# A change to a kernel

A Trainium2 kernel in raw Bass. Each change is traced through the code before it is run; then its result is given, and at the end why.

## The inputs

From the reference program:

~~~python
kernel_name = 'mk_dlrm_tower_d1_rec_r8_75e179'
~~~

The reference program's inputs, by name, type and shape:

~~~text
dense_ctx: float32 [2048, 16]
ids: int32 [2048, 40]
tbl_0: float32 [12500, 32]
tbl_1: float32 [125000, 32]
tbl_2: float32 [1000, 32]
tbl_3: float32 [1000, 32]
tbl_4: float32 [1250, 32]
tbl_5: float32 [1250, 32]
tbl_6: float32 [125000, 32]
tbl_7: float32 [1250, 32]
tbl_8: float32 [1250, 32]
tbl_9: float32 [1250, 32]
tbl_10: float32 [1250, 32]
tbl_11: float32 [12500, 32]
tbl_12: float32 [1000, 32]
tbl_13: float32 [1250, 32]
tbl_14: float32 [125000, 32]
tbl_15: float32 [1250, 32]
tbl_16: float32 [1250, 32]
tbl_17: float32 [1000, 32]
tbl_18: float32 [1250, 32]
tbl_19: float32 [1000, 32]
tbl_20: float32 [12500, 32]
tbl_21: float32 [12500, 32]
tbl_22: float32 [125000, 32]
tbl_23: float32 [12500, 32]
tbl_24: float32 [1000, 32]
tbl_25: float32 [1250, 32]
tbl_26: float32 [1250, 32]
tbl_27: float32 [125000, 32]
tbl_28: float32 [125000, 32]
tbl_29: float32 [12500, 32]
tbl_30: float32 [125000, 32]
tbl_31: float32 [1250, 32]
tbl_32: float32 [1000, 32]
tbl_33: float32 [1000, 32]
tbl_34: float32 [1000, 32]
tbl_35: float32 [1000, 32]
tbl_36: float32 [1000, 32]
tbl_37: float32 [1000, 32]
tbl_38: float32 [1000, 32]
tbl_39: float32 [1000, 32]
W_top1: float32 [32, 512]
b_top1: float32 [512]
W_top2: float32 [512, 256]
b_top2: float32 [256]
W_top3: float32 [256, 1]
L0_rec_W: float32 [780, 32, 32]
L0_rec_dense_w: float32 [780, 16]
L0_rec_dense_b: float32 [16]
L0_rec_gamma: float32 [16]
L0_rec_beta: float32 [16]
~~~

## The kernel

This version passes the check below.

~~~python
import concourse.bass as bass
import concourse.mybir as mybir
from concourse.alu_op_type import AluOpType as ALU
from contextlib import ExitStack
F32 = mybir.dt.float32
F32R = mybir.dt.float32r
I32 = mybir.dt.int32
BF16 = mybir.dt.bfloat16
FP16 = mybir.dt.float16
ACT = mybir.ActivationFunctionType
AX = mybir.AxisListType
FIELDS, EMB, DENSE, BATCH = 40, 32, 16, 2048
LN_EPS = 1e-3
SLOTS = 4
GROUPS = FIELDS // SLOTS
CB = 256
BT = CB // 128
CHUNKS = BATCH // CB
GATHERS = SLOTS * BT
HID1, HID2 = 512, 256
M1, M2 = HID1 // 128, HID2 // 128
TILE = SLOTS * EMB
DIAG_B = 9 * EMB
PICK_STEPS = 1
PICKS = PICK_STEPS * SLOTS
PICK_ROWS = 1000
PICK_P = 125
PICK_V = PICK_ROWS // PICK_P
PARTS = 3
TILES = BATCH // 128
LEAD = 3
WSTAGE = 850
STAGE = 4 * WSTAGE
def position_order():
    return list(range(FIELDS))
def batches_of_chunk():
    out = []
    for step in range(GROUPS):
        q = GROUPS - 1 - step
        if step % 2:
            out.append(("diag", q, q, step))
        partners = list(range(step - LEAD)) + list(range(step + 1, min(step + LEAD, GROUPS - 1) + 1))
        out += [("full", q, GROUPS - 1 - other, step) for other in partners]
    return out
BATCHES = batches_of_chunk()
NB = len(BATCHES)
W_WIDTH = {"full": SLOTS * TILE, "diag": 2 * (TILE + DIAG_B)}
W_START = [sum(W_WIDTH[b[0]] for b in BATCHES[:n]) for n in range(NB + 1)]
W_COLS = W_START[-1]
PIECES = W_COLS // STAGE
assert PIECES * STAGE == W_COLS and NB == 50
DIAG_WINDOW = {1: 0, 2: 2, 3: 5}
DIAG_SOURCE = {1: 3, 2: 1, 3: 2}
def first_batch(step):
    return min([n for n, b in enumerate(BATCHES) if b[3] == step], default=None)
def last_batch(step):
    if step % 2 == 0:
        return first_batch(step + 1)
    return max(n for n, b in enumerate(BATCHES) if b[3] == step)
T_RING = 3
U_RING = 4
def slots_of_chunk(ring, swapped):
    turn, out = list(range(ring)), []
    for b in range(NB):
        out.append(turn.pop(1 if b in swapped else 0))
        turn.append(out[-1])
    assert turn == list(range(ring))
    return out
T_SLOT = slots_of_chunk(T_RING, (14, 30))
U_SLOT = slots_of_chunk(U_RING, (8, 19, 33, 44))
def slot_age(b, slots):
    return min(age for age in range(1, NB) if slots[(b - age) % NB] == slots[b])
PREP = {1: (None, None, None, None, 0, 1), 2: (None, None, 1, None, 4, 5), 3: (2, 2, 5, None, 7, 8),
        4: (6, 6, 9, 2, 11, 12), 5: (9, 9, 13, 6, 14, 16), 6: (13, 13, 17, 9, 19, 21),
        7: (17, 17, 21, 13, 24, 26), 8: (22, 22, 26, 18, 31, 33), 9: (27, 27, 31, 23, 37, 39),
        10: (34, 34, 38, 28, 44, 46), 11: (40, 40, 44, 35, None, None),
        12: (47, 47, None, 41, None, None), 13: (None, None, None, 48, None, None)}
HI, LO, AGAIN, COLS, STACK0, STACK1 = range(6)
MLP_KINDS = [("rows", 0)] + [("turn", 0)] + [("layer1", m) for m in range(0, M1, 2)] \
    + [("layer2", m) for m in range(2 * M2)] + [("layer3", 0)]
MLP_STEPS = len(MLP_KINDS)
MLP_AT = dict(zip((3, 20, 22, 25, 29, 32, 36, 40, 43), range(MLP_STEPS)))
HSUM_AT = 3
LN_OPS = 10
ROOT_OP = 5
LN_AT = {5 + n + (2 if n > ROOT_OP else 0): n for n in range(LN_OPS)}
ROOT_AT = 5 + ROOT_OP + 1
INDEX_SPLIT = (PICK_STEPS + GROUPS) // 2
PIECE_AFTER = {0: 0, 1: 1, 2: 2, 3: 3}
FIRST_PIECES = len(PIECE_AFTER)
assert len(MLP_AT) == MLP_STEPS and max(LN_AT) < 20
def groups_for_batches():
    out, latest = {}, -1
    for b, (kind, q, k, _) in enumerate(BATCHES):
        need = GROUPS - 1 - min(q if kind == "diag" else k, k)
        if need > latest:
            out[b] = latest = need
    return out
COLS_FOR = groups_for_batches()
def steps_at(b, what):
    return [step for step, at in sorted(PREP.items()) if at[what] == b]
def side_uses(with_mlp, with_next):
    out = []
    for b in range(NB):
        if with_mlp and b in MLP_AT:
            out.append(("mlp", MLP_AT[b]))
        out += [("stack", step, half) for half in (0, 1) for step in steps_at(b, STACK0 + half)
                if step < GROUPS or with_next]
        out += [("cols", step) for step in steps_at(b, COLS) if step < GROUPS or with_next]
    return out
def pick_field(t):
    return position_order()[SLOTS * (GROUPS - 1 - t // SLOTS) + t % SLOTS]
def pieces_before(b):
    return min(PIECES, -(-W_START[b + 1] // STAGE) + 1)
def tower(nc, ids, pick_ids, iota, scratch, dense_ctx, tables, w_pairs, dense_w, dense_b, gamma, beta, eye, group_sum,
          w1, b1, w2, b2, w3, out):
    order = position_order()
    ctx = ExitStack()
    with ctx:
        def sb(name, shape, dt=F32):
            return ctx.enter_context(nc.sbuf_tensor(name, shape, dt))
        def sem(name):
            return ctx.enter_context(nc.semaphore(name))
        w_stack = sb("w_stack", [128, W_COLS], F32R)
        w_raw = sb("w_raw", [128, 2, WSTAGE])
        w_high = sb("w_high", [128, WSTAGE], F32R)
        w_low = sb("w_low", [128, WSTAGE], F32R)
        dw = sb("dw", [128, NB * SLOTS, DENSE])
        index = sb("index", [128, (GROUPS - PICK_STEPS) * GATHERS], I32)
        x_rows = sb("x_rows", [128, GROUPS, BT, TILE])
        x_halves = sb("x_halves", [128, 2, BT * SLOTS, 2, 2, EMB])
        x_stack = sb("x_stack", [128, 2, SLOTS, CB], F32R)
        x_cols = sb("x_cols", [128, 2 * GROUPS, CB])
        u = sb("u", [128, U_RING, SLOTS, CB])
        ident = sb("ident", [128, 128])
        gsum = sb("gsum", [128, DENSE])
        ones = sb("ones", [1, 128])
        db_row = sb("db_row", [1, DENSE])
        gamma_b = sb("gamma_b", [128, DENSE])
        beta_b = sb("beta_b", [128, DENSE])
        w1_sb = sb("w1_sb", [2 * DENSE, HID1])
        w2_sb = sb("w2_sb", [128, M1, HID2])
        w3_sb = sb("w3_sb", [128, M2])
        b1_sb = sb("b1_sb", [128, M1])
        b2_sb = sb("b2_sb", [128, M2])
        h_sums = sb("h_sums", [128, CB])
        h_rows = sb("h_rows", [128, BT, DENSE])
        ln_sum = sb("ln_sum", [128, BT])
        ln_mean = sb("ln_mean", [128, BT])
        ln_cent = sb("ln_cent", [128, BT, DENSE])
        ln_sq = sb("ln_sq", [128, BT, DENSE])
        ln_var = sb("ln_var", [128, BT])
        ln_ve = sb("ln_ve", [128, BT])
        ln_root = sb("ln_root", [128, BT])
        ln_rstd = sb("ln_rstd", [128, BT])
        ln_z = sb("ln_z", [128, BT, DENSE])
        ln_g = sb("ln_g", [128, BT, DENSE])
        z_rows = sb("z_rows", [128, BT, 2 * DENSE])
        z_cols = sb("z_cols", [2 * DENSE, CB])
        hid = w_raw[:, :, :].rearrange("p a n -> p (a n)")
        hid1 = hid[:, 0:M1 * CB].rearrange("p (m n) -> p m n", m=M1)
        hid2 = hid[:, M1 * CB:(M1 + M2) * CB].rearrange("p (m n) -> p m n", m=M2)
        y_row = sb("y_row", [1, CB])
        iota_sb = sb("iota_sb", [128, PICK_V])
        pool_cols = x_cols[0:PICK_P, :, :].rearrange("p a n -> p (a n)")
        n_parts = PICKS * PICK_V * PARTS * EMB
        parts = pool_cols[:, 0:n_parts // 2].bitcast(BF16).rearrange("p (t v s e) -> p t v s e", t=PICKS, v=PICK_V, s=PARTS)
        pick_table = pool_cols[:, n_parts // 2:n_parts // 2 + PICKS * PICK_V * EMB].rearrange(
            "p (t v e) -> p t v e", t=PICKS, v=PICK_V)
        own_cols = x_cols[:, GROUPS:2 * GROUPS, :].rearrange("p a n -> p (a n)")
        picked = own_cols[:, 0:TILES * TILE].rearrange("p (t r e) -> p t r e", t=TILES, r=SLOTS)
        part_rest = own_cols[0:PICK_P, TILES * TILE:GROUPS * CB].rearrange("p (i v e) -> p i v e", i=2, v=PICK_V)
        assert n_parts // 2 + PICKS * PICK_V * EMB <= GROUPS * CB
        one_hot = [u[0:PICK_P, i, :, :].rearrange("p a n -> p (a n)").bitcast(BF16) for i in range(U_RING)]
        halves_flat = x_halves[:, :, :, :, :, :].rearrange("p s g a h e -> p (s g a h e)")
        pick_ids_sb = halves_flat[0:PICKS, 0:BATCH].bitcast(I32)
        wide_ids = [halves_flat[:, i * BATCH // 2:(i + 1) * BATCH // 2].bitcast(FP16) for i in range(2)]
        ids_r = w_stack[0:PICKS, W_COLS - BATCH:W_COLS]
        select_r = w_stack[0:PICKS, W_COLS - BATCH - PICKS * 128:W_COLS - BATCH].rearrange("k (t m) -> k t m", t=PICKS)
        assert BATCH + PICKS * 128 <= STAGE
        t_ps = ctx.enter_context(nc.psum_tensor("t_ps", [128, T_RING, SLOTS, CB], F32))
        side_ps = ctx.enter_context(nc.psum_tensor("side_ps", [128, 512], F32))
        h_ps = ctx.enter_context(nc.psum_tensor("h_ps", [128, 512], F32))
        picks_ps = t_ps[:, 0:2, :, :].rearrange("p a r n -> p (a r n)").rearrange("p (k n) -> p k n", k=4)
        picks_ps = picks_ps[:, :, 0:4 * PARTS * EMB].rearrange("p k (t s e) -> p k t s e", t=4, s=PARTS)
        wide_ps = t_ps[:, 2, :, :].rearrange("p r n -> p (r n)")
        index_hi, index_lo = sem("index_hi"), sem("index_lo")
        gathered = [sem(f"gathered{s}") for s in range(GROUPS)]
        staged = [sem(f"staged{i}") for i in range(2)]
        w_in = sem("w_in")
        dw_in, ident_in, mlp_in = sem("dw_in"), sem("ident_in"), sem("mlp_in")
        gather_turn = sem("gather_turn")
        pick_ids_in, tables_in, iota_in = sem("pick_ids_in"), sem("tables_in"), sem("iota_in")
        ids_ok, wide_mm, wide_ok = sem("ids_ok"), sem("wide_mm"), sem("wide_ok")
        part_h, part_hr, part_m, part_l = sem("part_h"), sem("part_hr"), sem("part_m"), sem("part_l")
        hot, hot_used, pick_high, pick_add, pick_sum = sem("hot"), sem("hot_used"), sem("pick_high"), sem("pick_add"), sem("pick_sum")
        stored = sem("stored")
        dense_in, y_out = sem("dense_in"), sem("y_out")
        w_hi, w_lo = sem("w_hi"), sem("w_lo")
        x_hi, x_lo, x_dup = sem("x_hi"), sem("x_lo"), sem("x_dup")
        cols_tp, stack_tp = sem("cols_tp"), sem("stack_tp")
        cols_ok, stack_ok = sem("cols_ok"), sem("stack_ok")
        t_ok, u_ok, summed = sem("t_ok"), sem("u_ok"), sem("summed")
        h_out = sem("h_out")
        memset_ok = sem("memset_ok")
        mlp_mm, mlp_act, ln_op, root = sem("mlp_mm"), sem("mlp_act"), sem("ln_op"), sem("root")
        block = ctx.enter_context(nc.Block())
        small = [(gsum[:, :], group_sum), (db_row[:, :], dense_b), (gamma_b[:, :], gamma.to_broadcast([128, DENSE])),
                 (beta_b[:, :], beta.to_broadcast([128, DENSE])), (w1_sb[:, :], w1),
                 (w2_sb[:, :, :], w2.rearrange("(k p) n -> p k n", p=128)),
                 (w3_sb[:, :], w3), (b1_sb[:, :], b1), (b2_sb[:, :], b2)]
        def batch_no(c, b):
            return c * NB + b + 1
        def group_no(c, step):
            return c * GROUPS + step + 1
        def stack_no(c, step, half):
            return 2 * (c * GROUPS + step) + half + 1
        def mlp_no(c, n):
            return c * MLP_STEPS + n + 1
        def first(c):
            return isinstance(c, int) and c == 0
        def rows_of(c, step):
            if first(c) and step < PICK_STEPS:
                return picked[:, 0:BT, :, :].rearrange("p b s e -> p b (s e)")
            return x_rows[:, step % GROUPS, :, :]
        def rows_in(c, step):
            return 16 * c if step < PICK_STEPS else 16 * (c + 1) * GATHERS
        @block.gpsimd
        def _(pool):
            def gather(c, step):
                if step == PICK_STEPS:
                    pool.wait_ge(index_hi, 16 * (c + 1))
                if step == INDEX_SPLIT:
                    pool.wait_ge(index_lo, 16 * (c + 1))
                if not isinstance(c, int):
                    pool.wait_ge(stack_tp, stack_no(c - 1, step, 1))
                    pool.sem_inc(gather_turn, 1)
                for r in range(SLOTS):
                    table = tables[order[SLOTS * (GROUPS - 1 - step) + r]]
                    for bt in range(BT):
                        n = (step - PICK_STEPS) * GATHERS + r * BT + bt
                        pool.indirect_dma_start(
                            x_rows[:, step, bt, r * EMB:(r + 1) * EMB], None, table,
                            bass.IndirectOffsetOnAxis(ap=index[:, n:n + 1], axis=0),
                        ).then_inc(gathered[step], 16)
            for step in range(PICK_STEPS, GROUPS):
                gather(0, step)
            with pool.Fori(1, CHUNKS) as c:
                for step in range(PICK_STEPS, GROUPS):
                    gather(c, step)
        @block.sync
        def _(sp):
            half = (INDEX_SPLIT - PICK_STEPS) * GATHERS
            def load_indices(c, lo):
                if not isinstance(c, int) or c > 0:
                    for step in range(INDEX_SPLIT, GROUPS) if lo else range(PICK_STEPS, INDEX_SPLIT):
                        sp.wait_ge(gathered[step], rows_in(c - 1, step))
                src = ids[bass.ds(c, 1)].rearrange("a p n -> p (a n)")
                part = slice(half, None) if lo else slice(0, half)
                sp.dma_start(index[:, part], src[:, part]).then_inc(index_lo if lo else index_hi, 16)
            def load_piece(n):
                sp.dma_start(w_raw[:, n % 2, :], w_pairs[n]).then_inc(staged[n % 2], 16)
            def copy_piece(n):
                sp.wait_ge(w_lo, n + 1)
                if n == PIECES - 1:
                    sp.wait_ge(wide_ok, 4 * PICKS)
                for quarter in range(4):
                    at = n * STAGE + quarter * WSTAGE
                    for part in range(4):
                        half_of = w_high if part < 2 else w_low
                        sp.dma_start(w_stack[part * EMB:(part + 1) * EMB, at:at + WSTAGE].bitcast(F32),
                                     half_of[quarter * EMB:(quarter + 1) * EMB, :].bitcast(F32)).then_inc(w_in, 16)
                if n + 2 < PIECES:
                    load_piece(n + 2)
            def load_picked(c):
                sp.wait_ge(stack_tp, stack_no(c - 1, 0, 1))
                sp.dma_start(x_rows[:, 0, :, :].rearrange("p b n -> p (b n)"),
                             scratch[bass.ds(c, 1)].rearrange("a p n -> p (a n)")).then_inc(gathered[0], 16)
            load_indices(0, 0)
            sp.dma_start(pick_ids_sb, pick_ids).then_inc(pick_ids_in, 16)
            sp.dma_start(ident[:, :], eye).then_inc(ident_in, 16)
            for t in range(PICKS):
                sp.dma_start(pick_table[:, t], tables[pick_field(t)].rearrange("(p v) e -> p v e", v=PICK_V))\
                  .then_inc(tables_in, 16)
                if t == 0:
                    sp.dma_start(iota_sb[:, :], iota).then_inc(iota_in, 16)
            load_indices(0, 1)
            load_piece(0)
            load_piece(1)
            for s in range(SLOTS):
                sp.dma_start(dw[s * EMB:(s + 1) * EMB, :, :],
                             dense_w[s:s + 1].to_broadcast([EMB, NB * SLOTS, DENSE])).then_inc(dw_in, 16)
            for n in range(FIRST_PIECES):
                copy_piece(n)
                if n == 2:
                    load_indices(1, 0)
            sp.wait_ge(pick_sum, 2 * PICKS)
            sp.dma_start(scratch.rearrange("c p n -> p c n"),
                         picked.rearrange("p (c b) r e -> p c (b r e)", b=BT)).then_inc(stored, 16)
            copy_piece(FIRST_PIECES)
            sp.wait_ge(stored, 16)
            load_picked(1)
            load_indices(1, 1)
            for n in range(FIRST_PIECES + 1, PIECES):
                copy_piece(n)
            for dst, src in small:
                sp.dma_start(dst, src).then_inc(mlp_in, 16)
            with sp.Fori(2, CHUNKS) as c:
                load_indices(c, 0)
                load_indices(c, 1)
                load_picked(c)
        @block.scalar
        def _(act):
            def split_piece(n):
                act.wait_ge(staged[n % 2], 16 * (n // 2 + 1))
                if n >= 1:
                    act.wait_ge(w_in, 256 * n)
                nc.scalar.activation(w_high[:, :], w_raw[:, n % 2, :], ACT.Copy).then_inc(w_hi, 1)
            def widen_ids(t):
                if t >= 2:
                    act.wait_ge(hot, PICK_V * (t - 1))
                for k in range(4):
                    act.wait_ge(wide_mm, 4 * t + k + 1)
                    nc.scalar.activation(wide_ids[t % 2][:, k * 512:(k + 1) * 512],
                                         wide_ps[:, (k % 2) * 512:(k % 2 + 1) * 512], ACT.Copy).then_inc(wide_ok, 1)
            def split_table(t):
                act.wait_ge(tables_in, 16 * PICKS)
                nc.scalar.activation(parts[:, t, :, 0, :], pick_table[:, t], ACT.Copy).then_inc(part_h, 1)
                act.wait_ge(part_hr, t + 1)
                nc.scalar.activation(parts[:, t, :, 1, :], part_rest[:, t % 2], ACT.Copy).then_inc(part_m, 1)
            def high_picked(t):
                act.wait_ge(hot_used, PICK_V * (t + 1))
                own = picked[:, :, t, :].rearrange("p (k t) e -> p k t e", k=4)
                for i in range(2):
                    ks = slice(2 * i, 2 * i + 2)
                    nc.scalar.activation(own[:, ks], picks_ps[:, ks, :, 0, :], ACT.Copy).then_inc(pick_high, 1)
            def high_half(c, step):
                own = x_halves[:, step % 2]
                rows = rows_of(c, step).rearrange("p b (s e) -> p (b s) e", e=EMB)
                if first(c) and step == 0:
                    act.wait_ge(pick_sum, 2 * PICKS)
                else:
                    act.wait_ge(gathered[step % GROUPS], rows_in(c + step // GROUPS, step % GROUPS))
                if not first(c) or step >= 2:
                    act.wait_ge(stack_tp, stack_no(c, step - 2, 1))
                nc.scalar.activation(own[:, :, :, 0, :].bitcast(F32R),
                                     rows.unsqueeze(2).to_broadcast([128, BT * SLOTS, 2, EMB]),
                                     ACT.Copy).then_inc(x_hi, 1)
            def low_again(c, step):
                own = x_halves[:, step % 2]
                act.wait_ge(x_lo, group_no(c, step))
                nc.scalar.activation(own[:, :, 1, 1, :].bitcast(F32R), own[:, :, 0, 1, :].bitcast(F32R),
                                     ACT.Copy).then_inc(x_dup, 1)
            def cols_out(c, step, parity):
                block_no = (parity if step < GROUPS else 1 - parity) * GROUPS + GROUPS - 1 - step % GROUPS
                act.wait_ge(cols_tp, group_no(c, step))
                nc.scalar.activation(x_cols[:, bass.ds(block_no, 1), :].rearrange("p a n -> p (a n)"),
                                     side_ps[:, 0:CB], ACT.Copy).then_inc(cols_ok, 1)
            def stack_out(c, step, half):
                act.wait_ge(stack_tp, stack_no(c, step, half))
                if half == 0 and (not first(c) or step >= 2):
                    act.wait_ge(t_ok, batch_no(c, last_batch(step - 2) if step >= 2
                                               else last_batch(step - 2 + GROUPS) - NB))
                nc.scalar.activation(x_stack[:, step % 2, 2 * half:2 * half + 2, :],
                                     side_ps[:, :].rearrange("p (r n) -> p r n", r=2), ACT.Copy).then_inc(stack_ok, 1)
            def sums_out(c):
                act.wait_ge(summed, batch_no(c, NB - 1))
                nc.scalar.activation(h_sums[:, :], h_ps[:, 0:CB], ACT.Copy).then_inc(h_out, 1)
            def load_dense(c):
                act.dma_start(z_rows[:, :, DENSE:2 * DENSE],
                              dense_ctx[bass.ds(c, 1)].rearrange("a (b p) n -> p (a b) n", p=128))\
                   .then_inc(dense_in, 16)
            def norm_root(c):
                act.wait_ge(ln_op, c * LN_OPS + ROOT_OP + 1)
                nc.scalar.activation(ln_root[:, :], ln_ve[:, :], ACT.Sqrt).then_inc(root, 1)
            def mlp_step(c, n):
                kind, m = MLP_KINDS[n]
                act.wait_ge(mlp_mm, mlp_no(c, n))
                if kind == "rows":
                    op = nc.scalar.activation(h_rows[:, :, :], side_ps[:, 0:BT * DENSE]
                                              .rearrange("p (b d) -> p b d", d=DENSE), ACT.Copy)
                elif kind == "turn":
                    op = nc.scalar.activation(z_cols[:, :], side_ps[0:2 * DENSE, 0:CB], ACT.Copy)
                elif kind == "layer1":
                    for i in range(2):
                        op = nc.scalar.activation(hid1[:, m + i, :], side_ps[:, i * CB:(i + 1) * CB], ACT.Relu,
                                                  bias=b1_sb[:, m + i:m + i + 1])
                elif kind == "layer2":
                    at = m % 2 * 128
                    op = nc.scalar.activation(hid2[:, m // 2, at:at + 128], side_ps[:, 0:128], ACT.Relu,
                                              bias=b2_sb[:, m // 2:m // 2 + 1])
                else:
                    op = nc.scalar.activation(y_row[:, :], side_ps[0:1, 0:CB], ACT.Copy)
                op.then_inc(mlp_act, 1)
                if kind == "layer3":
                    act.wait_ge(mlp_act, mlp_no(c, n))
                    act.dma_start(out[bass.ds(c, 1), :], y_row[:, :]).then_inc(y_out, 16)
            def chunk(c, parity, before, after):
                pieces = FIRST_PIECES
                for b in range(NB):
                    if before is None:
                        while pieces < pieces_before(b):
                            split_piece(pieces)
                            pieces += 1
                    elif b == HSUM_AT:
                        sums_out(before)
                        load_dense(before)
                    if before is not None and b == ROOT_AT:
                        norm_root(before)
                    if before is not None and b in MLP_AT:
                        mlp_step(before, MLP_AT[b])
                    for half in (0, 1):
                        for step in steps_at(b, STACK0 + half):
                            if step < GROUPS or after is not None:
                                stack_out(c, step, half)
                    for step in steps_at(b, HI):
                        if step < GROUPS or after is not None:
                            high_half(c, step)
                    for step in steps_at(b, COLS):
                        if step < GROUPS or after is not None:
                            cols_out(c, step, parity)
                    for step in steps_at(b, AGAIN):
                        if step < GROUPS or after is not None:
                            low_again(c, step)
                if before is not None:
                    act.wait_ge(y_out, 16 * (before + 1))
            act.wait_ge(pick_ids_in, 16)
            nc.scalar.activation(ids_r, pick_ids_sb, ACT.Copy).then_inc(ids_ok, 1)
            act.wait_ge(ident_in, 16)
            nc.scalar.activation(select_r, ident[0:PICKS, 0:PICKS].unsqueeze(2).to_broadcast([PICKS, PICKS, 128]),
                                 ACT.Copy).then_inc(ids_ok, 1)
            act.wait_ge(ids_ok, 2)
            split_table(0)
            widen_ids(0)
            for t in range(PICKS):
                if t >= 1:
                    high_picked(t - 1)
                if t + 1 < PICKS:
                    split_table(t + 1)
                    widen_ids(t + 1)
                if t in PIECE_AFTER:
                    split_piece(PIECE_AFTER[t])
            high_picked(PICKS - 1)
            high_half(0, 0)
            cols_out(0, 0, 0)
            low_again(0, 0)
            high_half(0, 1)
            for half in (0, 1):
                stack_out(0, 0, half)
            low_again(0, 1)
            high_half(0, 2)
            for step in range(1, LEAD + 1):
                cols_out(0, step, 0)
            chunk(0, 0, None, 1)
            act.wait_ge(mlp_in, 16 * len(small))
            act.wait_ge(memset_ok, 3)
            nc.scalar.activation(ln_root[:, :], ln_ve[:, :], ACT.Sqrt)
            with act.Fori(1, CHUNKS - 1) as c:
                chunk(c, c % 2, c - 1, c + 1)
            chunk(CHUNKS - 1, (CHUNKS - 1) % 2, CHUNKS - 2, None)
            sums_out(CHUNKS - 1)
            load_dense(CHUNKS - 1)
            for n in range(MLP_STEPS):
                mlp_step(CHUNKS - 1, n)
                if n == 0:
                    norm_root(CHUNKS - 1)
            act.wait_ge(y_out, 16 * CHUNKS)
        @block.vector
        def _(dve):
            def split_piece(n):
                dve.wait_ge(w_hi, n + 1)
                nc.vector.tensor_tensor(w_low[:, :], w_raw[:, n % 2, :], w_high[:, :], ALU.subtract).then_inc(w_lo, 1)
            def split_table(t):
                dve.wait_ge(part_h, t + 1)
                nc.vector.tensor_tensor(part_rest[:, t % 2], pick_table[:, t], parts[:, t, :, 0, :],
                                        ALU.subtract).then_inc(part_hr, 1)
            def low_part(t):
                dve.wait_ge(part_m, t + 1)
                nc.vector.tensor_tensor(parts[:, t, :, 2, :], part_rest[:, t % 2], parts[:, t, :, 1, :],
                                        ALU.subtract).then_inc(part_l, 1)
            def one_hots(t, v):
                n = t * PICK_V + v
                if n >= U_RING:
                    dve.wait_ge(hot_used, n - U_RING + 1)
                nc.vector.tensor_scalar(one_hot[n % U_RING], wide_ids[t % 2][0:PICK_P, :],
                                        iota_sb[0:PICK_P, v:v + 1], None, ALU.is_equal).then_inc(hot, 1)
            def sum_parts(t):
                own = picked[:, :, t, :].rearrange("p (k t) e -> p k t e", k=4)
                for i in range(2):
                    ks = slice(2 * i, 2 * i + 2)
                    dve.wait_ge(pick_high, 2 * t + i + 1)
                    nc.vector.tensor_tensor(own[:, ks], own[:, ks], picks_ps[:, ks, :, 1, :],
                                            ALU.add).then_inc(pick_add, 1)
                for i in range(2):
                    ks = slice(2 * i, 2 * i + 2)
                    dve.wait_ge(pick_add, 2 * t + i + 1)
                    nc.vector.tensor_tensor(own[:, ks], own[:, ks], picks_ps[:, ks, :, 2, :],
                                            ALU.add).then_inc(pick_sum, 1)
            def lo_half(c, step):
                own = x_halves[:, step % 2]
                rows = rows_of(c, step).rearrange("p b (s e) -> p (b s) e", e=EMB)
                dve.wait_ge(x_hi, group_no(c, step))
                nc.vector.tensor_tensor(own[:, :, 0, 1, :].bitcast(F32R), rows,
                                        own[:, :, 0, 0, :].bitcast(F32R), ALU.subtract).then_inc(x_lo, 1)
            def multiply(c, b, parity):
                kind, q, k, step = BATCHES[b]
                dve.wait_ge(t_ok, batch_no(c, b))
                if b in COLS_FOR:
                    dve.wait_ge(cols_ok, group_no(c, COLS_FOR[b]))
                if not first(c) or b >= slot_age(b, U_SLOT):
                    dve.wait_ge(summed, batch_no(c, b) - slot_age(b, U_SLOT))
                if kind == "full":
                    x = x_cols[:, bass.ds(parity * GROUPS + k, 1), :].to_broadcast([128, SLOTS, CB])
                    nc.vector.tensor_tensor(u[:, U_SLOT[b]], t_ps[:, T_SLOT[b]], x, ALU.mult).then_inc(u_ok, 1)
                else:
                    x = x_cols[:, bass.ds(parity * GROUPS + q, 2), :].unsqueeze(2).to_broadcast([128, 2, 2, CB])
                    nc.vector.tensor_tensor(u[:, U_SLOT[b]].rearrange("p (g a) n -> p g a n", a=2),
                                            t_ps[:, T_SLOT[b]].rearrange("p (g a) n -> p g a n", a=2),
                                            x, ALU.mult).then_inc(u_ok, 1)
            def over_rows(ap):
                return ap.unsqueeze(1).to_broadcast([128, BT, DENSE])
            def over_dense(ap):
                return ap.unsqueeze(2).to_broadcast([128, BT, DENSE])
            def norm_op(c, n):
                if n == 0:
                    dve.wait_ge(mlp_act, mlp_no(c, 0))
                else:
                    dve.wait_ge(ln_op, c * LN_OPS + n)
                if n == 0:
                    op = nc.vector.tensor_reduce(ln_sum[:, :], h_rows[:, :, :], AX.X, ALU.add)
                elif n == 1:
                    op = nc.vector.tensor_scalar(ln_mean[:, :], ln_sum[:, :], 1.0 / DENSE, None, ALU.mult)
                elif n == 2:
                    op = nc.vector.tensor_tensor(ln_cent[:, :, :], h_rows[:, :, :], over_dense(ln_mean[:, :]), ALU.subtract)
                elif n == 3:
                    op = nc.vector.tensor_tensor(ln_sq[:, :, :], ln_cent[:, :, :], ln_cent[:, :, :], ALU.mult)
                elif n == 4:
                    op = nc.vector.tensor_reduce(ln_var[:, :], ln_sq[:, :, :], AX.X, ALU.add)
                elif n == 5:
                    op = nc.vector.tensor_scalar(ln_ve[:, :], ln_var[:, :], 1.0 / DENSE, LN_EPS, ALU.mult, ALU.add)
                elif n == 6:
                    dve.wait_ge(root, c + 1)
                    op = nc.vector.reciprocal(ln_rstd[:, :], ln_root[:, :])
                elif n == 7:
                    op = nc.vector.tensor_tensor(ln_z[:, :, :], ln_cent[:, :, :], over_dense(ln_rstd[:, :]), ALU.mult)
                elif n == 8:
                    op = nc.vector.tensor_tensor(ln_g[:, :, :], ln_z[:, :, :], over_rows(gamma_b[:, :]), ALU.mult)
                else:
                    op = nc.vector.tensor_tensor(z_rows[:, :, 0:DENSE], ln_g[:, :, :], over_rows(beta_b[:, :]), ALU.add)
                op.then_inc(ln_op, 1)
            def chunk(c, parity, before, after):
                pieces = FIRST_PIECES
                for b in range(NB):
                    if before is None:
                        while pieces < pieces_before(b):
                            split_piece(pieces)
                            pieces += 1
                    multiply(c, b, parity)
                    if before is not None and b in LN_AT:
                        norm_op(before, LN_AT[b])
                    for step in steps_at(b, LO):
                        if step < GROUPS or after is not None:
                            lo_half(c, step)
            nc.vector.memset(h_ps[:, 0:CB], 0.0).then_inc(memset_ok, 1)
            nc.vector.memset(ones[:, :], 1.0).then_inc(memset_ok, 1)
            nc.vector.memset(ln_ve[:, :], 1.0).then_inc(memset_ok, 1)
            dve.wait_ge(iota_in, 16)
            split_table(0)
            low_part(0)
            for t in range(PICKS):
                dve.wait_ge(wide_ok, 4 * (t + 1))
                for v in range(PICK_V):
                    one_hots(t, v)
                    if v == 1 and t >= 1:
                        sum_parts(t - 1)
                    if v == 0 and t + 1 < PICKS:
                        split_table(t + 1)
                    if v == 4 and t + 1 < PICKS:
                        low_part(t + 1)
                if t in PIECE_AFTER:
                    split_piece(PIECE_AFTER[t])
            sum_parts(PICKS - 1)
            for step in range(3):
                lo_half(0, step)
            chunk(0, 0, None, 1)
            dve.wait_ge(mlp_in, 16 * len(small))
            with dve.Fori(1, CHUNKS - 1) as c:
                chunk(c, c % 2, c - 1, c + 1)
            chunk(CHUNKS - 1, (CHUNKS - 1) % 2, CHUNKS - 2, None)
            for n in range(LN_OPS):
                norm_op(CHUNKS - 1, n)
        @block.tensor
        def _(pe):
            def side_free(c, uses, n):
                if n > 0:
                    use = uses[n - 1]
                    if use[0] == "cols":
                        pe.wait_ge(cols_ok, group_no(c, use[1]))
                    elif use[0] == "stack":
                        pe.wait_ge(stack_ok, stack_no(c, use[1], use[2]))
                    else:
                        pe.wait_ge(mlp_act, mlp_no(c - 1, use[1]))
            def transpose_rows(c, step):
                if first(c) and step == 0:
                    pe.wait_ge(pick_sum, 2 * PICKS)
                else:
                    pe.wait_ge(gathered[step % GROUPS], rows_in(c + step // GROUPS, step % GROUPS))
                for bt in range(BT):
                    last = nc.tensor.transpose(side_ps[:, bt * 128:(bt + 1) * 128], rows_of(c, step)[:, bt, :],
                                               ident[:, :])
                last.then_inc(cols_tp, 1)
            def transpose_halves(c, step, half):
                pe.wait_ge(x_dup, group_no(c, step))
                for r in (0, 1):
                    for bt in range(BT):
                        rows = x_halves[:, step % 2, bt * SLOTS + 2 * half + r].rearrange("p a h e -> p (a h e)")
                        at = r * CB + bt * 128
                        last = nc.tensor.transpose(side_ps[:, at:at + 128], rows, ident[:, :])
                last.then_inc(stack_tp, 1)
            def products(c, b, w_ready):
                kind, q, k, step = BATCHES[b]
                if w_ready:
                    pe.wait_ge(w_in, 256 * w_ready)
                if b == first_batch(step):
                    pe.wait_ge(stack_ok, stack_no(c, step, 1))
                if not first(c) or b >= slot_age(b, T_SLOT):
                    pe.wait_ge(u_ok, batch_no(c, b) - slot_age(b, T_SLOT))
                w = W_START[b]
                if kind == "full":
                    for r in range(SLOTS):
                        last = nc.tensor.matmul(t_ps[:, T_SLOT[b], r], w_stack[:, w + r * TILE:w + (r + 1) * TILE],
                                                x_stack[:, step % 2, r], start=True, stop=True)
                else:
                    for g, group_step in enumerate((step, step - 1)):
                        own = x_stack[:, group_step % 2]
                        nc.tensor.matmul(t_ps[:, T_SLOT[b], 2 * g], w_stack[:, w:w + TILE], own[:, 0],
                                         start=True, stop=True)
                        for slot in (1, 2, 3):
                            at = w + TILE + DIAG_WINDOW[slot] * EMB
                            last = nc.tensor.matmul(t_ps[:, T_SLOT[b], 2 * g + 1], w_stack[:, at:at + TILE],
                                                    own[:, DIAG_SOURCE[slot]], start=slot == 1, stop=slot == 3)
                        w += TILE + DIAG_B
                last.then_inc(t_ok, 1)
            def sums(c, b):
                pe.wait_ge(u_ok, batch_no(c, b))
                if b == 0 and (not isinstance(c, int) or c > 0):
                    pe.wait_ge(h_out, c)
                for r in range(SLOTS):
                    last = nc.tensor.matmul(h_ps[32 * r:32 * r + DENSE, 0:CB], dw[:, b * SLOTS + r, :],
                                            u[:, U_SLOT[b], r], start=b == 0, stop=b == NB - 1)
                last.then_inc(summed, 1)
            def mlp_step(c, n):
                kind, m = MLP_KINDS[n]
                if n >= 1:
                    pe.wait_ge(mlp_act, mlp_no(c, n - 1))
                if kind == "rows":
                    pe.wait_ge(h_out, c + 1)
                    for bt in range(BT):
                        dst = side_ps[:, bt * DENSE:(bt + 1) * DENSE]
                        nc.tensor.matmul(dst, h_sums[:, bt * 128:(bt + 1) * 128], gsum[:, :], start=True, stop=False)
                        last = nc.tensor.matmul(dst, ones[:, :], db_row[:, :], start=False, stop=True)
                elif kind == "turn":
                    pe.wait_ge(ln_op, (c + 1) * LN_OPS)
                    pe.wait_ge(dense_in, 16 * (c + 1))
                    for bt in range(BT):
                        last = nc.tensor.transpose(side_ps[0:2 * DENSE, bt * 128:(bt + 1) * 128],
                                                   z_rows[:, bt, :], ident[:, :])
                elif kind == "layer1":
                    for i in range(2):
                        last = nc.tensor.matmul(side_ps[:, i * CB:(i + 1) * CB],
                                                w1_sb[:, (m + i) * 128:(m + i + 1) * 128], z_cols[:, :],
                                                start=True, stop=True)
                elif kind == "layer2":
                    at = m % 2 * 128
                    for k in range(M1):
                        last = nc.tensor.matmul(side_ps[:, 0:128], w2_sb[:, k, m // 2 * 128:(m // 2 + 1) * 128],
                                                hid1[:, k, at:at + 128], start=k == 0, stop=k == M1 - 1)
                else:
                    for k in range(M2):
                        last = nc.tensor.matmul(side_ps[0:1, 0:CB], w3_sb[:, k:k + 1], hid2[:, k, :],
                                                start=k == 0, stop=k == M2 - 1)
                last.then_inc(mlp_mm, 1)
            def chunk(c, before, after):
                uses = side_uses(before is not None, after is not None)
                n = 0
                if before is None:
                    pe.wait_ge(memset_ok, 3)
                pe.wait_ge(cols_ok, group_no(c, LEAD))
                for b in range(NB):
                    if b % 2 == 0:
                        for ahead in (b, b + 1):
                            products(c, ahead, -(-W_START[ahead + 1] // STAGE) if before is None else 0)
                    else:
                        for behind in (4, 3):
                            if b >= behind:
                                sums(c, b - behind)
                            elif before is not None:
                                sums(before, NB + b - behind)
                    if before is not None and b in MLP_AT:
                        side_free(c, uses, n)
                        mlp_step(before, MLP_AT[b])
                        n += 1
                    for half in (0, 1):
                        for step in steps_at(b, STACK0 + half):
                            if step < GROUPS or after is not None:
                                side_free(c, uses, n)
                                transpose_halves(c, step, half)
                                n += 1
                    for step in steps_at(b, COLS):
                        if step < GROUPS or after is not None:
                            side_free(c, uses, n)
                            transpose_rows(c, step)
                            n += 1
                assert n == len(uses)
            def spread_ids(t, ks):
                for k in ks:
                    if 4 * t + k >= 2:
                        pe.wait_ge(wide_ok, 4 * t + k - 1)
                    nc.tensor.matmul(wide_ps[:, (k % 2) * 512:(k % 2 + 1) * 512], select_r[:, t, :],
                                     ids_r[:, k * 512:(k + 1) * 512], start=True, stop=True).then_inc(wide_mm, 1)
            def pick(t):
                pe.wait_ge(part_l, t + 1)
                for v in range(PICK_V):
                    n = t * PICK_V + v
                    pe.wait_ge(hot, n + 1)
                    rows = parts[:, t, v].rearrange("p s e -> p (s e)")
                    for i in range(TILES):
                        if v == 0 and t >= 1 and i % (TILES // 2) == 0:
                            pe.wait_ge(pick_sum, 2 * t - 1 + i // (TILES // 2))
                        last = nc.tensor.matmul(picks_ps[:, i // 4, i % 4].rearrange("p s e -> p (s e)"),
                                                one_hot[n % U_RING][:, i * 128:(i + 1) * 128], rows,
                                                start=v == 0 and i % 4 == 0, stop=v == PICK_V - 1 and i % 4 == 3)
                    last.then_inc(hot_used, 1)
                    if v in (2, 5) and t + 1 < PICKS:
                        spread_ids(t + 1, (0, 1) if v == 2 else (2, 3))
            pe.wait_ge(ids_ok, 2)
            spread_ids(0, range(4))
            for t in range(PICKS):
                pick(t)
            transpose_rows(0, 0)
            pe.wait_ge(cols_ok, group_no(0, 0))
            transpose_halves(0, 0, 0)
            pe.wait_ge(stack_ok, stack_no(0, 0, 0))
            transpose_halves(0, 0, 1)
            pe.wait_ge(stack_ok, stack_no(0, 0, 1))
            for step in range(1, LEAD + 1):
                transpose_rows(0, step)
                if step < LEAD:
                    pe.wait_ge(cols_ok, group_no(0, step))
            pe.wait_ge(dw_in, 16 * SLOTS)
            chunk(0, None, 1)
            pe.wait_ge(mlp_in, 16 * len(small))
            with pe.Fori(1, CHUNKS - 1) as c:
                chunk(c, c - 1, c + 1)
            chunk(CHUNKS - 1, CHUNKS - 2, None)
            for b in range(NB - 3, NB):
                sums(CHUNKS - 1, b)
            for n in range(MLP_STEPS):
                mlp_step(CHUNKS - 1, n)
def pair_layout():
    out = []
    for b, (kind, q, k, _) in enumerate(BATCHES):
        w = W_START[b]
        if kind == "full":
            for r in range(SLOTS):
                for s in range(SLOTS):
                    out.append((w + r * TILE + s * EMB, b * SLOTS + r, s, SLOTS * q + r, SLOTS * k + s))
        else:
            for g in range(2):
                base = SLOTS * (q + g)
                for s in (1, 2, 3):
                    out.append((w + s * EMB, b * SLOTS + 2 * g, s, base, base + s))
                for s in (1, 2, 3):
                    at = w + TILE + (DIAG_WINDOW[s] + s) * EMB
                    out.append((at, b * SLOTS + 2 * g + 1, s, base + DIAG_SOURCE[s], base + s))
                w += TILE + DIAG_B
    return out
def kernel(**inputs):
    import numpy as np
    import concourse.bacc as bacc
    from concourse.bass_utils import run_bass_kernel_spmd
    arr = {k: np.asarray(v) for k, v in inputs.items()}
    order = position_order()
    w_in, dense_in = arr["L0_rec_W"], arr["L0_rec_dense_w"]
    w_pairs = np.zeros((EMB, W_COLS), np.float32)
    pick_fields = [pick_field(t) for t in range(PICKS)]
    assert all(arr[f"tbl_{f}"].shape == (PICK_ROWS, EMB) for f in pick_fields)
    dense_w = np.zeros((SLOTS, NB * SLOTS, DENSE), np.float32)
    for col, tile, slot, i, j in pair_layout():
        fi, fj = order[i], order[j]
        lo, hi = min(fi, fj), max(fi, fj)
        pair = lo * (FIELDS - 1) - lo * (lo - 1) // 2 + hi - lo - 1
        w_pairs[:, col:col + EMB] = w_in[pair] if fi < fj else w_in[pair].T
        dense_w[slot, tile] = dense_in[pair]
    fields = [order[SLOTS * (GROUPS - 1 - s) + r] for s in range(PICK_STEPS, GROUPS) for r in range(SLOTS)]
    ids = arr["ids"][:, fields].reshape(CHUNKS, BT, 128, len(fields)).transpose(0, 2, 3, 1)
    ids = np.ascontiguousarray(ids.reshape(CHUNKS, 128, len(fields) * BT))
    w_pairs = w_pairs.reshape(EMB, PIECES, 4, WSTAGE).transpose(1, 2, 0, 3).reshape(PIECES, 128, WSTAGE)
    data = {
        "ids": ids,
        "pick_ids": arr["ids"][:, pick_fields].T,
        "iota": np.minimum(np.arange(128)[:, None] * PICK_V + np.arange(PICK_V), PICK_ROWS).astype(np.float32),
        "dense_ctx": arr["dense_ctx"].reshape(CHUNKS, CB, DENSE),
        **{f"tbl_{f}": arr[f"tbl_{f}"] for f in range(FIELDS)},
        "w_pairs": w_pairs,
        "dense_w": dense_w,
        "dense_b": arr["L0_rec_dense_b"].reshape(1, DENSE),
        "gamma": arr["L0_rec_gamma"].reshape(1, DENSE),
        "beta": arr["L0_rec_beta"].reshape(1, DENSE),
        "eye": np.eye(128, dtype=np.float32),
        "group_sum": np.tile(np.eye(32, DENSE, dtype=np.float32), (SLOTS, 1)),
        "w1": arr["W_top1"],
        "b1": np.ascontiguousarray(arr["b_top1"].reshape(M1, 128).T),
        "w2": arr["W_top2"],
        "b2": np.ascontiguousarray(arr["b_top2"].reshape(M2, 128).T),
        "w3": np.ascontiguousarray(arr["W_top3"].reshape(M2, 128).T),
    }
    nc = bacc.Bacc("TRN2", target_bir_lowering=False, num_devices=1)
    arrays, aps = {}, {}
    for name, a in data.items():
        arrays[f"in_{name}"] = np.ascontiguousarray(a)
        aps[name] = nc.dram_tensor(f"in_{name}", a.shape, mybir.dt.from_np(a.dtype), kind="ExternalInput").ap()
    out = nc.dram_tensor("out", (CHUNKS, CB), F32, kind="ExternalOutput").ap()
    scratch = nc.dram_tensor("scratch", (CHUNKS, 128, BT * TILE), F32, kind="Internal").ap()
    tower(nc, aps["ids"], aps["pick_ids"], aps["iota"], scratch, aps["dense_ctx"], [aps[f"tbl_{f}"] for f in range(FIELDS)], aps["w_pairs"],
          aps["dense_w"], aps["dense_b"], aps["gamma"], aps["beta"], aps["eye"], aps["group_sum"],
          aps["w1"], aps["b1"], aps["w2"], aps["b2"], aps["w3"], out)
    r = run_bass_kernel_spmd(nc, [arrays], core_ids=[0])
    return r.results[0]["out"].reshape(BATCH, 1)
~~~

## The check

Each version is built for the chip and then run in the instruction-level simulator with its race detector on. The run must end, and the outputs must be finite and agree with the reference within bounds. A version can fail by a data race, a semaphore race, a deadlock, NaN or inf, wrong values, a read of memory that it has not written, or a refusal by the build. The simulator fills memory that was never written with NaN and refuses most reads of bytes that still belong to an earlier tile.

## Change 1, to the kernel above

~~~diff
--- before.py
+++ after.py
@@ -123,8 +123,7 @@
             return ctx.enter_context(nc.semaphore(name))
         w_stack = sb("w_stack", [128, W_COLS], F32R)
         w_raw = sb("w_raw", [128, 2, WSTAGE])
-        w_high = sb("w_high", [128, WSTAGE], F32R)
-        w_low = sb("w_low", [128, WSTAGE], F32R)
+        w_high = sb("w_high", [128, 2, WSTAGE], F32R)
         dw = sb("dw", [128, NB * SLOTS, DENSE])
         index = sb("index", [128, (GROUPS - PICK_STEPS) * GATHERS], I32)
         x_rows = sb("x_rows", [128, GROUPS, BT, TILE])
@@ -259,19 +258,21 @@
                 part = slice(half, None) if lo else slice(0, half)
                 sp.dma_start(index[:, part], src[:, part]).then_inc(index_lo if lo else index_hi, 16)
             def load_piece(n):
+                if n >= 2:
+                    sp.wait_ge(w_in, 256 * (n - 1))
                 sp.dma_start(w_raw[:, n % 2, :], w_pairs[n]).then_inc(staged[n % 2], 16)
             def copy_piece(n):
                 sp.wait_ge(w_lo, n + 1)
                 if n == PIECES - 1:
                     sp.wait_ge(wide_ok, 4 * PICKS)
                 for quarter in range(4):
+                    if quarter == 2 and 1 <= n < PIECES - 1:
+                        load_piece(n + 1)
                     at = n * STAGE + quarter * WSTAGE
                     for part in range(4):
-                        half_of = w_high if part < 2 else w_low
+                        half_of = w_high[:, n % 2, :] if part < 2 else w_raw[:, n % 2, :]
                         sp.dma_start(w_stack[part * EMB:(part + 1) * EMB, at:at + WSTAGE].bitcast(F32),
                                      half_of[quarter * EMB:(quarter + 1) * EMB, :].bitcast(F32)).then_inc(w_in, 16)
-                if n + 2 < PIECES:
-                    load_piece(n + 2)
             def load_picked(c):
                 sp.wait_ge(stack_tp, stack_no(c - 1, 0, 1))
                 sp.dma_start(x_rows[:, 0, :, :].rearrange("p b n -> p (b n)"),
@@ -313,9 +314,7 @@
         def _(act):
             def split_piece(n):
                 act.wait_ge(staged[n % 2], 16 * (n // 2 + 1))
-                if n >= 1:
-                    act.wait_ge(w_in, 256 * n)
-                nc.scalar.activation(w_high[:, :], w_raw[:, n % 2, :], ACT.Copy).then_inc(w_hi, 1)
+                nc.scalar.activation(w_high[:, n % 2, :], w_raw[:, n % 2, :], ACT.Copy).then_inc(w_hi, 1)
             def widen_ids(t):
                 if t >= 2:
                     act.wait_ge(hot, PICK_V * (t - 1))
@@ -469,7 +468,8 @@
         def _(dve):
             def split_piece(n):
                 dve.wait_ge(w_hi, n + 1)
-                nc.vector.tensor_tensor(w_low[:, :], w_raw[:, n % 2, :], w_high[:, :], ALU.subtract).then_inc(w_lo, 1)
+                nc.vector.tensor_tensor(w_raw[:, n % 2, :].bitcast(F32R), w_raw[:, n % 2, :], w_high[:, n % 2, :],
+                                        ALU.subtract).then_inc(w_lo, 1)
             def split_table(t):
                 dve.wait_ge(part_h, t + 1)
                 nc.vector.tensor_tensor(part_rest[:, t % 2], pick_table[:, t], parts[:, t, :, 0, :],
~~~

### Trace

1. The diff, in order.
   - Allocation: `w_low` goes and `w_high` becomes `[128, 2, WSTAGE]`. The bytes are equal.
   - `load_piece(n)`: new `sp.wait_ge(w_in, 256 * (n - 1))` for n >= 2.
   - `copy_piece(n)`: `load_piece(n + 1)` is issued before quarter 2 for 1 <= n < PIECES-1. The low parts are read from `w_raw[:, n % 2, :]`. The trailing `load_piece(n + 2)` goes.
   - ACT `split_piece`: `act.wait_ge(w_in, 256 * n)` goes and the output is `w_high[:, n % 2, :]`.
   - DVE `split_piece`: the subtraction writes over `w_raw[:, n % 2, :]` as F32R.

2. Sizes. 45 full batches of 512 columns plus 5 diag batches of 832 give 27200 columns. STAGE is 3400, so PIECES = 8. Loads 0 and 1 come from the prologue. Copies 1..6 issue loads 2..7. Every piece is loaded once, and the last trip, n = 7, loads nothing. `staged[n % 2]` still sees pieces 0, 2, 4, 6 and 1, 3, 5, 7 in order, so the threshold 16*(n//2+1) counts correctly.

3. The in-place subtraction. Output and first input are the same bytes with the same pattern, element for element, and both are 4-byte types. `tensor_tensor` has no 2-port mode for fp32, so the half-and-half overlap hazard the Trainium skill describes for 2x_2P on its VectorE page does not apply. The value is written through an F32R view, as `w_low` was, and the DMA moves it between F32 views of equal shape, [32, 850]. The operands are legal. ACT's read of `w_raw` precedes the write through `w_hi`, and the DMA's read follows through `sp.wait_ge(w_lo, n + 1)`.

4. Could the later load cause a deadlock? Piece 2 at the picks: ACT's `split_piece(2)` after t=2 needs `staged[0]` at 32, from load 2 inside copy 1. Copy 1 needs w_lo 2, which comes from the splits after t=1 on both engines. Nothing earlier depends on piece 2. Piece 5: ACT needs load 5, inside copy 4, behind w_lo 5 and w_in 1024. Since one batch adds at most 832 columns, `pieces_before` rises by at most one per batch, so split 4 lies in an earlier batch than split 5 on both engines. Between copies 4 and 5 SP waits, beside the gathers in `load_indices(1, 1)`, for `stored` and for `stack_tp` of chunk 0 step 0, met before chunk 0 starts. No cycle appears.

5. What did the removed ACT wait do? In the old code `act.wait_ge(w_in, 256 * n)` stood before the split of piece n, and copy n waits on `w_lo` n+1, which follows that split. So no DMA of piece n could be issued until all 16 DMAs of pieces 0..n-1 had landed. Every multiple of 256 in `w_in` therefore had one meaning. That wait guarded two things: the reuse of `w_high`, and the exactness of the counter for PE.

6. Is exactness restored elsewhere? The new wait, at n = 1:
   - copy 1 passes `w_lo >= 2`. The chain behind it is DVE split 1, `w_hi` 2, ACT split 1, `staged[1]` 16. None of these waits on `w_in`.
   - quarters 0 and 1 issue 2*4 = 8 DMAs, each `.then_inc(w_in, 16)`, up to 128.
   - then `load_piece(2)` runs `sp.wait_ge(w_in, 256)`.

   Piece 0 contributes 256 in full. But the counter can gather up to 384 from the 24 DMAs issued by then. With seven quarter transfers of piece 1 landed (112) and 144 from piece 0, the wait passes with seven copies of piece 0 unfinished.

7. Does queue order rescue it? All copies are on SP. The Trainium skill's DMA page says completion is not FIFO per issuing engine, and that with two DMAs in flight sharing a semaphore, a later one's early engine completions can fill the earlier one's count. Its sixteen engines finish independently, so even without whole transfers overtaking, partial +1 writes mix. Issue order therefore does not close this.

8. Consequence on the buffers. `load_piece(2)` writes `w_raw[:, 0, :]`, from which piece 0's low parts (parts 2 and 3) are still being read by DMAs whose completion the count does not prove. ACT's `split_piece(2)` then overwrites `w_high[:, 0, :]` with `staged[0]` as its guard. A middle trip, n = 4: load 5 waits for 1024 while up to 128 from piece 4 are in flight, with 1152 possible. The same ambiguity holds at each of n = 1..6.

9. PE's waits. `pe.wait_ge(w_in, 256 * w_ready)` with w_ready = 1 at batch 0 means piece 0 landed. By then the picks are past. For w_ready = 4, piece 4's first eight DMAs are issued after w_lo 5 alone, and can supply part of the 1024. So `w_stack` reads also rest on a count that several sets of increments can meet. w_ready = 8, 2048, is exact, being the total.

10. The `hid` alias. `hid1` and `hid2` lie over `w_raw`, which copy DMAs now read to the end. The last batch of chunk 0 waits for w_in 2048, all 128 DMAs, and `mlp_mm` carries that to ACT before `layer1` writes. This one is closed by the exact total.

11. Forecast. Values would probably come out right on an ordinary schedule, since SP's copies are far apart during the picks. The fault is that `w_in` is shared by two pieces in flight while waits name intermediate totals. The earliest place is the wait for 256 in `load_piece(2)`, met by increments of pieces 0 and 1 alike. The unordered overwrite of `w_raw[:, 0, :]` is its consequence, so a semaphore race ranks ahead of a data race. The remaining chance of passing lies in a detector that takes one queue's completions as ordered.

Verdict before the run: it fails with a semaphore race (chance of passing: 14 in 100).

### Result

The version failed with a semaphore race.

~~~text
SemaphoreRace: SP (I-619) waits for semaphore $114 w_in >= 256, which can be met by SP (I-593) (incremented it to 16), SP (I-594) (incremented it to 32), SP (I-595) (incremented it to 48), SP (I-596) (incremented it to 64), SP (I-597) (incremented it to 80), SP (I-598) (incremented it to 96), SP (I-599) (incremented it to 112), SP (I-600) (incremented it to 128), SP (I-601) (incremented it to 144), SP (I-602) (incremented it to 160), SP (I-603) (incremented it to 176), SP (I-604) (incremented it to 192), SP (I-605) (incremented it to 208), SP (I-606) (incremented it to 224), SP (I-607) (incremented it to 240), SP (I-608) (incremented it to 256) and also by SP (I-601) (incremented it to 144), SP (I-602) (incremented it to 160), SP (I-603) (incremented it to 176), SP (I-604) (incremented it to 192), SP (I-605) (incremented it to 208), SP (I-606) (incremented it to 224), SP (I-607) (increme
~~~

## Trying a fix

Step 6 found it: SP I-619 is the `w_in >= 256` wait in `load_piece(2)`; I-593 to I-608 are piece 0, the message's second list, cut short, again starts at I-601. Each parity needs its own counter; step 9's PE waits need the same cure.

~~~diff
--- before.py
+++ after.py
@@ -187,5 +187,5 @@
         gathered = [sem(f"gathered{s}") for s in range(GROUPS)]
         staged = [sem(f"staged{i}") for i in range(2)]
-        w_in = sem("w_in")
+        w_in = [sem(f"w_in{i}") for i in range(2)]
         dw_in, ident_in, mlp_in = sem("dw_in"), sem("ident_in"), sem("mlp_in")
         gather_turn = sem("gather_turn")
@@ -260,5 +260,5 @@
             def load_piece(n):
                 if n >= 2:
-                    sp.wait_ge(w_in, 256 * (n - 1))
+                    sp.wait_ge(w_in[n % 2], 256 * (n // 2))
                 sp.dma_start(w_raw[:, n % 2, :], w_pairs[n]).then_inc(staged[n % 2], 16)
             def copy_piece(n):
@@ -273,5 +273,5 @@
                         half_of = w_high[:, n % 2, :] if part < 2 else w_raw[:, n % 2, :]
                         sp.dma_start(w_stack[part * EMB:(part + 1) * EMB, at:at + WSTAGE].bitcast(F32),
-                                     half_of[quarter * EMB:(quarter + 1) * EMB, :].bitcast(F32)).then_inc(w_in, 16)
+                                      half_of[quarter * EMB:(quarter + 1) * EMB, :].bitcast(F32)).then_inc(w_in[n % 2], 16)
             def load_picked(c):
                 sp.wait_ge(stack_tp, stack_no(c - 1, 0, 1))
@@ -621,5 +621,5 @@
                 kind, q, k, step = BATCHES[b]
                 if w_ready:
-                    pe.wait_ge(w_in, 256 * w_ready)
+                    pe.wait_ge(w_in[(w_ready - 1) % 2], 256 * ((w_ready + 1) // 2))
                 if b == first_batch(step):
                     pe.wait_ge(stack_ok, stack_no(c, step, 1))
~~~

Copies of piece n+2 follow load n+2, which waits for all 256 increments of piece n on the same counter, so every multiple of 256 names whole pieces. PE's `w_ready` starts at 1 and rises by at most one per batch, so its single waits cover both parities, up to 1024 on each, before `hid` is written. The new risks are an index slip, one more semaphore, and a hidden fault in the in-place subtraction; none shows on recounting. Chance of passing: 90 in 100.

The patched version passed the check.

The run confirms the cure: with a counter per parity, every multiple of 256 stands for whole pieces, for SP and for PE. It was not run on a chip. The in-place subtraction, the doubled `w_high` and the later load stay, and no overlap is given up. PE's single wait rests on `w_ready` rising by at most one per batch, which no assertion guards. No hunk was tested alone.

## Why change 1 failed

An increment that a wait did not count is safe when ordered after the wait or after the counted increments; the Trainium skill's DMA page denies that issue order supplies this. Before the change, `act.wait_ge(w_in, 256 * n)` supplied it by holding back the split of piece n, and so its copies. By that page a run on a chip could go wrong, since `w_raw[:, 0, :]` may be overwritten while copies still read it; not run.

The trace in hindsight. The forecast was right, and steps 6 and 7 decided it. Step 5's "two things" is one short: through `w_hi` the removed wait also kept DVE's split of piece n from overwriting `w_low` while copies of piece n-1 read it.

Step 4 says the waits for `stored` and `stack_tp` are "met before chunk 0 starts". That is false for `stored`: the store follows `pick_sum`, and nothing orders its completion before chunk 0. No cycle follows.

Step 9's "after w_lo 5 alone" is false: `sp.wait_ge(pick_sum, 2 * PICKS)` precedes `copy_piece(FIRST_PIECES)` on SP. That wait does not prove 1024, so the second fault that step 9 names, PE's inexact waits, stands; it is removed in the patched version. The result settles the doubt in step 11 about a lenient detector.

To carry over. When a wait is removed, for instance because its buffer is now doubled, check whether it also kept the increments of successive DMA batches apart on a shared semaphore. A wait for an intermediate total is safe if each increment of the next batch is ordered after that wait or after the increments that it counts.
